# A change to a kernel

A Trainium2 kernel in raw Bass. Each change is traced through the code before it is run; then its result is given, and at the end why.

## The inputs

The reference program's inputs, by name, type and shape:

~~~text
L0_attn_a_x: float32 [4, 512, 256]
L0_attn_a_Wq: float32 [256, 1280]
L0_attn_a_Wdkv: float32 [256, 64]
L0_attn_a_Wkr: float32 [256, 64]
L0_attn_a_Wukv: float32 [64, 512]
L0_attn_a_Wo: float32 [256, 256]
L0_attn_b_residual: float32 [2, 256, 256]
L0_attn_b_W_in: float32 [256, 1344]
L0_attn_b_conv_w: float32 [768, 4]
L0_attn_b_conv_b: float32 [768]
L0_attn_b_A_log: float32 [64]
L0_attn_b_D: float32 [64]
L0_attn_b_dt_bias: float32 [64]
L0_attn_b_norm_w: float32 [512]
L0_attn_b_W_out: float32 [512, 256]
L0_attn_b_mup_vector: float32 [1344]
L0_ffn_W1: float32 [8, 256, 512]
L0_ffn_b1: float32 [8, 512]
L0_ffn_W2: float32 [8, 512, 512]
L0_ffn_b2: float32 [8, 512]
L0_ffn_W3: float32 [8, 512, 256]
L0_ffn_b3: float32 [8, 256]
L0_ffn_Wg: float32 [256, 8]
L0_ffn_bg: float32 [8]
~~~

## The kernel

This version passes the check below. Parts that the changes do not touch are left out, as marked.

~~~python
import itertools
from contextlib import ExitStack
import numpy as np
import concourse.bass as bass
from concourse import mybir
F32 = mybir.dt.float32
F16 = mybir.dt.float16
BF16 = mybir.dt.bfloat16
I32 = mybir.dt.int32
ALU = mybir.AluOpType
ACT = mybir.ActivationFunctionType
AX = mybir.AxisListType
ds = bass.ds
P = 128
B, S, D = 4, 512, 256
NT = B * S // P
# ... lines 17 to 34 left out
class Tensors:
    def __init__(self, nc, ctx, stage):
        self.nc, self.ctx, self.stage, self.sems = nc, ctx, stage, []
    def sb(self, name, shape, dt=F32):
        return self.ctx.enter_context(self.nc.sbuf_tensor(f"{self.stage}_{name}", shape, dt))
    def banks(self, n=8):
        return [self.ctx.enter_context(self.nc.psum_tensor(f"{self.stage}_bank{i}", [P, 512], F32)) for i in range(n)]
    def slab(self, name, size):
        self.sb(name + "_fit", [P, (-self.nc.sbuf_base) % 32 // 4 + 8])
        at = self.nc.sbuf_base + (-self.nc.sbuf_base) % 32
# ... lines 45 to 48 left out
    def sem(self, name):
        self.sems.append(self.ctx.enter_context(self.nc.semaphore(f"{self.stage}_{name}")))
        return self.sems[-1]
# ... lines 52 to 64 left out
def wait_alone(eng, sem, value, passed):
    eng.wait_ge(sem, value)
    eng.sem_inc(passed, 1)
class Chain:
    def __init__(self, eng, sem, passed=None):
        self.eng, self.sem, self.passed, self.base, self.n = eng, sem, passed, 0, 0
    def __call__(self, ins):
# ... lines 72 to 75 left out
        else:
            wait_alone(self.eng, self.sem, self.base + self.n, self.passed)
# ... lines 78 to 106 left out
def layer_norm_stage(nc, stage, X, XTh, XTl, identf, make_alongside):
    G = NT // TB
    with ExitStack() as ctx:
# ... lines 110 to 123 left out
        def _(dve):
            link = Chain(dve, ordered)
            def statistics(g):
# ... lines 127 to 132 left out
                dve.tensor_scalar(mv[:, tiles_of(g), 1], mv[:, tiles_of(g), 1], EPS, None, ALU.add).then_inc(var_ready, 1)
# ... lines 134 to 190 left out
        def _(pe):
            for g in range(G):
# ... lines 193 to 196 left out
                for k in range(KD):
                    for i in range(TB):
                        ins = pe.transpose(bank[g % 2 * KD + k][:, i * P:(i + 1) * P], ring[:, g % 2, i, k * P:(k + 1) * P],
                                           identf[:, :])
# ... lines 201 to 207 left out
def constants_stage(nc, x, cos, sin, X, identf, identb, upper_neg, cosT, sinT):
    with ExitStack() as ctx:
# ... lines 210 to 219 left out
        def _(pool):
            pool.memset(identf[:, :], 0.0).then_inc(cleared, 1)
            pool.memset(upper_neg[:, :], 0.0).then_inc(cleared, 1)
            pool.wait_ge(cleared, 2)
            pool.affine_select(out=identf[:, :], in_=identf[:, :], compare_op=ALU.not_equal, fill=1.0, base=0,
# ... lines 225 to 228 left out
            pool.tensor_copy(identb[:, :], identf[:, :]).then_inc(made, 1)
            pool.wait_ge(made, 3)
def attention_stage(nc, X, XTh, XTl, weights, identf, identb, upper_neg, cosT, sinT, ffn_w, split_w, nope, xn_rows):
# ... lines 232 to 235 left out
    with ExitStack() as ctx:
# ... lines 237 to 255 left out
        sem = t.sem
# ... lines 257 to 264 left out
        passed, zeros_made, rows_cleared, ones_made = sem("passed"), sem("zeros_made"), sem("rows_cleared"), sem("ones_made")
# ... lines 266 to 282 left out
        nth = {job: n for n, job in enumerate(done)}
        nth_second = {job: n for n, job in enumerate(j for j in done if j[0] != "lat")}
        turn = {job: n for n, job in enumerate(j for j in done if j[0] in ("pair", "kr"))}
# ... lines 286 to 293 left out
        def _(sp):
# ... lines 295 to 304 left out
            def put_nope(job):
# ... lines 306 to 309 left out
                for x, part in enumerate((qnh, qnl) if what == "qn" else (knh, knl)):
                    sp.dma_start(nope[what == "kn", x, :, :].rearrange("(t p) n -> p t n", p=P), part[:, :, :]).then_inc(nope_out[what], 16)
            def get_nope(job, half):
# ... lines 313 to 317 left out
                for r, x in enumerate((0, 0, 1) if what == "qn" else (0, 1, 0)):
# ... lines 319 to 322 left out
            def get_keys(b, half):
                heads = slice(half * NH // 2, (half + 1) * NH // 2)
                sp.wait_ge(rope_low, turn["kr", b] + 1)
                sp.dma_start(KB[0:DR, heads, :], krl[:, :].unsqueeze(1).broadcast_to([DR, NH // 2, S])).then_inc(nope_in[half], 16)
            def assemble(pr):
# ... lines 328 to 331 left out
                for x in range(2):
                    rows = slice(x * DR, (x + 1) * DR)
                    sp.dma_start(Q[0:DR, 2 * p + x, :, :], pair[rows, pr % 2, 0, :].unsqueeze(1).broadcast_to([DR, 2, S])
# ... lines 335 to 375 left out
        def _(pe):
# ... lines 377 to 387 left out
            def turn_output(b, k):
                for i in range(TB):
                    ins = pe.transpose(bank[k][:, i * P:(i + 1) * P], O[:, b % 2, i, k * P:(k + 1) * P], identf[:, :])
# ... lines 391 to 471 left out
            def transpose_probs(g, c):
# ... lines 473 to 477 left out
                for j in range(n // P):
                    ins = pe.transpose(bk[:, j * P:(j + 1) * P], prob[:, g % 2, at + j * P:at + (j + 1) * P], identf[:, :])
# ... lines 480 to 594 left out
        def _(dve):
# ... lines 596 to 610 left out
            def outputs(g):
                at = g % 2 * 2 * P
                return bank[7][:, at:at + TB * 2 * (DH + 1)].rearrange("p (i x d) -> p i x d", x=2, d=DH + 1)
            def invert_sums(g):
                dve.wait_ge(out_ready, g + 1)
                dve.reciprocal(rinv[:, :].unsqueeze(2), outputs(g)[:, :, 0, DH:DH + 1]).then_inc(inverted, 1)
                dve.tensor_copy(both[:, :, :], outputs(g)[:, :, 1, 0:DH]).then_inc(inverted, 1)
                dve.wait_ge(inverted, 3 * g + 2)
                dve.tensor_tensor(both[:, :, :], outputs(g)[:, :, 0, 0:DH], both[:, :, :], ALU.add).then_inc(inverted, 1)
            def normalise(g):
                b, h = divmod(g, NH)
                dve.wait_ge(inverted, 3 * g + 3)
                dve.tensor_tensor(O[:, b % 2, :, h * DH:(h + 1) * DH], both[:, :, :],
                                  rinv[:, :].unsqueeze(2).broadcast_to([P, TB, DH]), ALU.mult).then_inc(out_copied, 1)
            def drain(job, x):
# ... lines 626 to 642 left out
                elif what == "op":
                    xt = X[:, n * TB + 2 * x:n * TB + 2 * x + 2, :].rearrange("p i d -> p (i d)")
                    ins = dve.tensor_tensor(xt, bank[x][:, :], xt, ALU.add)
# ... lines 646 to 694 left out
        def _(pool):
            def sum_rope(job):
# ... lines 697 to 700 left out
                wait_alone(pool, first_drained, nth[job] + 1, passed)
                wait_alone(pool, second_drained, nth_second[job] + 1, passed)
                if r >= 2:
                    wait_alone(pool, rope_high, r - 1, passed)
                pool.tensor_tensor(rope[:, r % 2, :], turned[:, r % 2, 0, :], turned[:, r % 2, 1, :], ALU.add).then_inc(summed, 1)
            def low_rope(job):
# ... lines 707 to 710 left out
                wait_alone(pool, rope_high, r + 1, passed)
                if what == "kr":
                    if n:
                        for half in range(2):
                            wait_alone(pool, nope_in[half], HALF_IN * n, passed)
# ... lines 716 to 719 left out
            def high_piece(n):
                wait_alone(pool, piece_in[n % 2], 16 * (n // 2 + 1), passed)
                if n >= 2:
                    wait_alone(pool, piece_out[n % 2], 16 * (n // 2), passed)
                pool.tensor_copy(halves[:, n % 2, 0, :], piece[:, n % 2, :]).then_inc(piece_high, 1)
            def low_piece(n):
                wait_alone(pool, piece_high, n + 1, passed)
# ... lines 727 to 739 left out
def ffn_stage(nc, stage, ins, X, split_w, xn_rows, y_rows, row_moves, c, out):
    G, C = NT // TB, UNITS
    PAIR = TOPK * NT
    identf = c["identf"]
    with ExitStack() as ctx:
        t = Tensors(nc, ctx, stage)
        sb, sem = t.sb, t.sem
# ... lines 747 to 759 left out
        XTh, XTl = (t.at(n, [P, 2, KD, S], F16, second + i * 2 * KD * S * 2) for i, n in enumerate(("XTh", "XTl")))
# ... lines 761 to 768 left out
        tile_start, before, ones = sb("tile_start", [P, NTILE]), sb("before", [P, P], BF16), sb("ones", [P, P], BF16)
# ... lines 770 to 783 left out
        gate, total = sb("gate", [P, TOPK, NT]), sb("total", [P, NT])
# ... lines 785 to 823 left out
        def _(sp):
            sp.dma_start(wg[:, :, :], ins["L0_ffn_Wg"].rearrange("(k p) n -> p k n", p=P)).then_inc(loaded, 16)
            sp.dma_start(bg[:, :], ins["L0_ffn_bg"].unsqueeze(0).broadcast_to([P, NE])).then_inc(loaded, 16)
# ... lines 827 to 833 left out
            sp.dma_start(b3b[:, :, :], ins["L0_ffn_b3"].unsqueeze(0).broadcast_to([P, NE, D])).then_inc(biases, 16)
# ... lines 835 to 853 left out
        def _(pool):
# ... lines 855 to 900 left out
            for at, g in enumerate(BY_POOL):
                pool.wait_ge(weighed, at + 1)
                x = X[:, g * TB:(g + 1) * TB, :]
                pool.tensor_tensor(x, x, back[:, G + g, :, :], ALU.add).then_inc(summed, 1)
        @block.tensor
        def _(pe):
            def turn(g):
# ... lines 908 to 911 left out
                for k in range(KD):
                    for i in range(TB):
                        ins_ = pe.transpose(bank[g % 2 * KD + k][:, i * P:(i + 1) * P], XN[:, g * TB + i, k * P:(k + 1) * P],
                                            identf[:, :])
# ... lines 916 to 942 left out
            def transpose_in(j, par):
                pe.wait_ge(xs_loaded[par], 16 * units_of(j, par))
                for k in range(KD):
                    for a in range(units(j)):
                        at = k * width(j) + a * P
                        ins_ = pe.transpose(bank[0][:, at:at + P], xs[:, par, a, k * P:(k + 1) * P], identf[:, :])
# ... lines 949 to 1001 left out
        def _(act):
# ... lines 1003 to 1056 left out
            for g in BY_POOL:
                act.wait_ge(back_loaded[G + g], 16)
                for n in range(TB):
                    ins_ = act.activation(back[:, G + g, n, :], back[:, G + g, n, :], ACT.Copy,
                                          scale=gate[:, 1, g * TB + n:g * TB + n + 1])
# ... lines 1062 to 1069 left out
        def _(dve):
            link = Chain(dve, ordered)
            def statistics(g):
# ... lines 1073 to 1079 left out
                dve.tensor_scalar(mv[:, tiles_of, 1], mv[:, tiles_of, 1], EPS, None, ALU.add).then_inc(var_ready, 1)
# ... lines 1081 to 1110 left out
            wide = lambda a: a.unsqueeze(2).broadcast_to(grid)
            both_k = lambda a: a.unsqueeze(1).broadcast_to(two)
            dve.wait_ge(loaded, 32)
            dve.wait_ge(logits_ready, G)
            link(dve.tensor_tensor(logit[:, :, :], bank[4][:, 0:NT * NE].rearrange("p (n e) -> p n e", e=NE),
                                   bg[:, :].unsqueeze(1).broadcast_to(grid), ALU.add))
# ... lines 1117 to 1123 left out
            link(dve.scalar_tensor_tensor(rest[:, :, :], mask[:, 0, :, :], -1e30, logit[:, :, :], ALU.mult, ALU.add))
# ... lines 1125 to 1129 left out
            dve.tensor_tensor(both[:, :, :], mask[:, 0, :, :], mask[:, 1, :, :], ALU.add).then_inc(both_ready, 1)
# ... lines 1131 to 1134 left out
            link(dve.tensor_tensor_scan(flat(running), flat(keep), flat(counts), 0.0, ALU.mult, ALU.add))
            link(dve.tensor_scalar(filled_i[:, :], running[:, :, NT - 1], float(P - 1), None, ALU.add))
# ... lines 1137 to 1141 left out
            link(dve.tensor_tensor_scan(both_sizes(ends), both_sizes(apart), both_sizes(sizes), 0.0, ALU.mult, ALU.add))
            dve.tensor_tensor(running[:, :, :], running[:, :, :], counts[:, :, :], ALU.subtract)
            link(dve.scalar_tensor_tensor(ends[:, 1, :], ends[:, 0, NE - 1:NE].broadcast_to([P, NE]), float(WIDE * ST), ends[:, 1, :],
                                          ALU.max, ALU.add))
            link(dve.tensor_tensor(begin[:, :, :], ends[:, :, :], sizes[:, :, :], ALU.subtract))
            dve.tensor_tensor(jump[:, :], begin[:, 1, :], ends[:, 0, :], ALU.subtract)
            link(dve.tensor_tensor(running[:, :, :], running[:, :, :], begin[:, 0, :].unsqueeze(2).broadcast_to([P, NE, NT]), ALU.add))
            dve.wait_ge(ranks_ready, 2)
            link(dve.tensor_tensor(where[:, :, :], bank[5][:, 0:NT * NE].rearrange("p (n e) -> p n e", e=NE),
                                   running[:, :, :].rearrange("p e n -> p n e"), ALU.add))
            per_expert = lambda a: a.unsqueeze(1).broadcast_to(grid)
            link(dve.tensor_tensor(same[:, :, :], where[:, :, :], per_expert(ends[:, 0, :]), ALU.is_ge))
            link(dve.tensor_tensor(same[:, :, :], same[:, :, :], per_expert(jump[:, :]), ALU.mult))
            link(dve.tensor_tensor(where[:, :, :], where[:, :, :], same[:, :, :], ALU.add))
            link(dve.tensor_tensor(picked[:, :, :, :], mask[:, :, :, :], both_k(where[:, :, :]), ALU.mult))
            link(dve.tensor_reduce(slot_f[:, :].rearrange("p (k n) -> p k n", k=TOPK), picked[:, :, :, :], AX.X, ALU.add))
# ... lines 1158 to 1161 left out
            dve.tensor_tensor(at_col[:, :, :], cols16[:, :].unsqueeze(1).broadcast_to([P, PAIR, C]),
                              col_f[:, :].unsqueeze(2).broadcast_to([P, PAIR, C]), ALU.is_equal)
            link(dve.scalar_tensor_tensor(row_f[:, :], col_f[:, :], -float(P), slot_f[:, :], ALU.mult, ALU.add))
# ... lines 1165 to 1168 left out
            link(dve.tensor_tensor(past[:, :, :], tile_start[:, :].unsqueeze(2).broadcast_to(tiles_e),
                                   both_sizes(ends).unsqueeze(1).broadcast_to(tiles_e), ALU.is_ge))
            dve.wait_ge(index_ready, 1)
            dve.tensor_copy(from_rows[:, :], bank[7][:, 0:C]).then_inc(from_ready, 1)
            link(dve.tensor_reduce(tile_e[:, :], past[:, :, :], AX.X, ALU.add))
# ... lines 1174 to 1177 left out
            link(dve.tensor_tensor(place_f[:, :], second_f[:, :], bank[7][:, 0:C], ALU.add))
            link(dve.scalar_tensor_tensor(second_f[:, :], place_f[:, :], 0.0, spare_f[:, :], ALU.is_equal, ALU.mult))
            dve.tensor_tensor(to_rows[:, :], second_f[:, :], place_f[:, :], ALU.add).then_inc(to_ready, 1)
            dve.wait_ge(exp_ready, 1)
            dve.tensor_tensor(picked[:, :, :, :], mask[:, :, :, :], both_k(prob[:, :, :]), ALU.mult)
            link(dve.tensor_reduce(total[:, :], prob[:, :, :], AX.X, ALU.add))
            dve.reciprocal(total[:, :], total[:, :])
            link(dve.tensor_reduce(gate[:, :, :], picked[:, :, :, :], AX.X, ALU.add))
            link(dve.tensor_tensor(gate[:, :, :], gate[:, :, :], total[:, :].unsqueeze(1).broadcast_to([P, TOPK, NT]), ALU.mult))
# ... lines 1187 to 1201 left out
            def finish(j, par):
# ... lines 1203 to 1206 left out
                dve.tensor_tensor(y[:, par, 0:a, :], bank[5][:, 0:a * D].rearrange("p (a d) -> p a d", a=a),
                                  b3b[:, ds(e, 1), :].broadcast_to([P, a, D]), ALU.add).then_inc(y_ready, 1)
# ... lines 1209 to 1222 left out
            for at, (k, g) in enumerate(order):
# ... lines 1224 to 1228 left out
                for n in range(TB):
                    dve.scalar_tensor_tensor(X[:, g * TB + n, :], back[:, k * G + g, n, :], gate[:, k, g * TB + n:g * TB + n + 1],
                                             X[:, g * TB + n, :], ALU.mult, ALU.add).then_inc(added, 1)
SH, SP_, SS, SK = 64, 8, 128, 4
CH = 64
SD = SH * SP_
CONV = SD + 2 * SS
CB = CONV // P
PROJ = SD + CONV + SH
XB = SD // P
# ... lines 1239 to 1241 left out
class SsmWeights:
# ... lines 1243 to 1250 left out
    def sync(self, sp):
        ins, loaded = self.ins, self.loaded
        col = lambda name: ins["L0_attn_b_" + name].unsqueeze(1)
        sp.dma_start(self.w, ins["ssm_W_in"].rearrange("(k p) n -> p k n", p=P)).then_inc(self.w_loaded, 16)
        sp.dma_start(self.mup, ins["ssm_mup_vector"].unsqueeze(0).broadcast_to([P, PROJ])).then_inc(self.w_loaded, 16)
        for half in range(2):
            rows = slice(half * SH, (half + 1) * SH)
# ... lines 1258 to 1284 left out
def ssm_project_stage(nc, XTh, XTl, weights, outs, identf, b_rows):
    wih, wil, conv_w, conv_b, dt_bias, neg_a = weights[:-1]
    zs, skip, dtx, G, CT, FT, Etok, dec, piece = outs
    d_col = weights[-1]
    PAIRS = B // 2
    NC = PAIRS * S // CH
    ORDER = [XB, XB + 1] + list(range(XB))
    with ExitStack() as ctx:
        t = Tensors(nc, ctx, "proj")
        sb, sem = t.sb, t.sem
        taps = sb("taps", [P, 3, S])
        xc = sb("xc", [P, XB, S])
        bc = sb("bc", [P, S])
        wdh, wdl = sb("wdh", [P, KD, 3 * SH], F16), sb("wdl", [P, KD, 3 * SH], F16)
        hi16, lo16 = sb("hi16", [P, PAIRS, S], F16), sb("lo16", [P, PAIRS, S], F16)
        dtt = sb("dtt", [P, B, TB, SH])
# ... lines 1301 to 1304 left out
        three = lambda a, at: (a[:, last + at:last + at + 3, :].rearrange("p a n -> p (a n)").rearrange("p (c n) -> p c n", c=NC))
        u, e, dA, dT = two(zs, 0), two(zs, 2), two(zs, 2), two(skip, 0)
        suffix, ends, Ftok = [three(dtx, 0), three(skip, 1)], two(dtx, 0), starts[:, :]
        bank = t.banks()
        names = ("cleared wd_ready dt_psum dt_read dt_exp dt_u dt_done da_done ft_done suffix_done steps hi_done lo_done "
                 "conv_psum copied tapped silu z_psum z_done xt_psum xt_done b_psum b_done g_psum g_done "
                 "turn_psum turned pieces b_stored ordered pool_ordered passed").split()
# ... lines 1312 to 1314 left out
        half = lambda x: slice(x * CH, (x + 1) * CH)
        channels = identf[:, :].rearrange("p (g x n) -> p x g n", g=4, x=2)
        heads = identf[:, :].rearrange("p (b x h) -> p x b h", b=2, x=2)
        @block.tensor
        def _(pe):
# ... lines 1320 to 1323 left out
            for r in range(PAIRS):
                for bb in range(2):
                    b = 2 * r + bb
                    w = slice((1 - bb) * SH, (3 - bb) * SH)
# ... lines 1328 to 1339 left out
            def gate(b, c):
                pe.wait_ge(s["z_done"], b * XB + c + 1)
                for k in range(KD):
                    w = slice(c * P, (c + 1) * P)
                    ins = product3(pe, bank[3 + c % 2][:, :], (wih[:, k, w], wil[:, k, w]), (XTh[:, k, tok(b)], XTl[:, k, tok(b)]),
                                   k == 0, k == KD - 1)
                ins.then_inc(s["z_psum"], 1)
            def turn_b(b):
                pe.wait_ge(s["silu"], b * CB + 1)
                pe.wait_ge(s["g_done"], b + 1)
                for i in range(TB):
                    ins = pe.transpose(bank[7][:, i * P:(i + 1) * P], bc[:, i * P:(i + 1) * P], identf[:, :])
                ins.then_inc(s["b_psum"], 1)
            def multiply_g(b):
                pe.wait_ge(s["silu"], b * CB + 2)
                pe.wait_ge(s["b_done"], b + 1)
                for i in range(TB):
                    for par in range(2):
                        at = slice((2 * i + par) * CH, (2 * i + par + 1) * CH)
                        for x in range(2):
                            ins = pe.matmul(bank[7][half(x), at], bc[:, at], CT[:, b * TB + i, par * CH:(par + 1) * CH], start=True, stop=True)
                ins.then_inc(s["g_psum"], 1)
            def turn_x(b, late):
# ... lines 1363 to 1367 left out
                for i in (2 * late, 2 * late + 1):
                    pe.wait_ge(s["xt_done"], b * TB + i + 1)
                    for par in range(2):
                        for c in range(XB):
                            at = (par * XB + c) * CH
                            for x in range(2):
                                ins = pe.matmul(bank[5 + i % 2][half(x), at:at + CH], xc[:, c, i * P + par * CH:i * P + (par + 1) * CH],
                                                channels[:, x, :, :], start=True, stop=True)
                    ins.then_inc(s["xt_psum"], 1)
            def turn_by_heads(rows, before, chunks_read):
                pe.wait_ge(s["xt_done"], 2 + chunks_read)
                pe.wait_ge(s["turned"], before)
                for r in range(PAIRS):
                    for c in range(2 * TB):
                        for x in range(2):
                            ins = pe.matmul(bank[5 + r][half(x), c * CH:(c + 1) * CH], rows[:, r * S + c * CH:r * S + (c + 1) * CH],
                                            heads[:, x, :, :], start=True, stop=True)
                    ins.then_inc(s["turn_psum"], 1)
            def turn_carried():
                pe.wait_ge(s["turned"], PAIRS)
                for r in range(PAIRS):
                    for i in range(TB):
                        ins = pe.transpose(bank[5 + r][:, i * P:(i + 1) * P], FT[:, r, i * P:(i + 1) * P], identf[:, :])
                    ins.then_inc(s["turn_psum"], 1)
            def spread_ends(par):
                pe.wait_ge(s["turned"], (3 + par) * PAIRS)
                end = par * CH + CH - 1
                for r in range(PAIRS):
                    pe.matmul(bank[5 + r][:, :], identf[:, end:end + 1].broadcast_to([P, P]), Ftok[:, r * S:(r + 1) * S],
# ... lines 1397 to 1400 left out
            for b in range(B):
                for c in range(XB):
                    conv_block(b, c + 2)
                    gate(b, c)
# ... lines 1405 to 1429 left out
        def _(act):
# ... lines 1431 to 1459 left out
            def skipped(b, c):
# ... lines 1461 to 1465 left out
                act.activation(skip[:, b * XB + c, :], xc[:, c, :], ACT.Copy, scale=d_col[:, c:c + 1])
            def gate(b, i):
                act.wait_ge(s["z_psum"], b * TB + i + 1)
                if b == B - 1 and i == 0:
                    act.wait_ge(s["dt_done"], 1)
                if b == B - 1 and i == 2:
                    act.wait_ge(s["lo_done"], 1)
                    act.wait_ge(s["suffix_done"], 1)
                act.activation(zs[:, b * TB + i, :], bank[3 + i % 2][:, :], ACT.Silu).then_inc(s["z_done"], 1)
# ... lines 1475 to 1491 left out
            for N in range(NB):
# ... lines 1493 to 1502 left out
                if n < XB:
                    gate(b, n)
                if n == 0 and b:
                    skipped(b - 1, XB - 1)
# ... lines 1507 to 1533 left out
            skipped(B - 1, XB - 1)
# ... lines 1535 to 1538 left out
        def _(dve):
# ... lines 1540 to 1544 left out
            dve.tensor_copy(wdh[:, :, SH:2 * SH], wih[:, :, PROJ - SH:PROJ])
            dve.tensor_copy(wdl[:, :, SH:2 * SH], wil[:, :, PROJ - SH:PROJ]).then_inc(s["wd_ready"], 1)
            link(dve.memset(starts[:, :], 0.0))
            def sum_taps(b, n):
                dve.wait_ge(s["copied"], b * CB + n + 1)
                c, x, acc = ORDER[n], bank[n % 3], taps[:, n % 3, :]
                for back in range(1, SK):
                    w = conv_w[:, c, SK - 1 - back:SK - back]
                    ins = dve.scalar_tensor_tensor(acc[:, back:S], x[:, 0:S - back], w, acc[:, back:S], ALU.mult, ALU.add)
# ... lines 1554 to 1557 left out
            def softplus():
# ... lines 1559 to 1561 left out
                for term in LOG_SERIES[-2::-1]:
                    steps(dve.scalar_tensor_tensor(dT, dT, term, e, ALU.add, ALU.mult))
                    yield
                dve.wait_ge(s["dt_u"], 1)
                dve.tensor_tensor(dT, dT, u, ALU.add).then_inc(s["dt_done"], 1)
                yield
            def decays():
                first_steps = lambda a: a.rearrange("p (i n) -> p i n", n=CH)[:, :, 0:1]
# ... lines 1570 to 1574 left out
                dve.tensor_tensor_scan(FT[:, :, :].rearrange("p r n -> p (r n)"), dA, starts[:, :], 0.0, ALU.mult, ALU.add).then_inc(s["ft_done"], 1)
# ... lines 1576 to 1587 left out
        def _(pool):
            link = Chain(pool, s["pool_ordered"], s["passed"])
            pool.memset(suffix[0][:, :, CH - 1:], 1.0)
            wait_alone(pool, s["da_done"], 1, s["passed"])
            wait_alone(pool, s["turn_psum"], PAIRS, s["passed"])
            pool.memset(suffix[1][:, :, CH - 1:], 1.0)
            link(pool.tensor_copy(suffix[0][:, :, 0:CH - 1], dA.rearrange("p (c n) -> p c n", n=CH)[:, :, 1:CH]))
            for k in range(6):
                a, out = suffix[k % 2], suffix[1 - k % 2] if k < 5 else ends.rearrange("p (c n) -> p c n", n=CH)
                ins = pool.tensor_tensor(out[:, :, 0:CH], a[:, :, 0:CH], a[:, :, (1 << k):(1 << k) + CH], ALU.mult)
# ... lines 1598 to 1602 left out
            wait_alone(pool, s["turned"], PAIRS, s["passed"])
            def weigh(n):
                wait_alone(pool, s["xt_done"], n + 3, s["passed"])
                dt = dtt[:, :, :, :].rearrange("p b i h -> p (b i) h")[:, n, :]
                x = per_head(dtx[:, n, :])
                pool.tensor_tensor(x, x, dt.unsqueeze(2).broadcast_to([P, SH, SP_]), ALU.mult)
# ... lines 1609 to 1611 left out
        def _(sp):
# ... lines 1613 to 1615 left out
            def spread_halves(part, src):
                for r in range(PAIRS):
                    for bb in range(2):
                        sp.dma_start(piece[part * SH:(part + 1) * SH, 2 * r + bb, :], src[bb * SH:(bb + 1) * SH, r, :]).then_inc(s["pieces"], 16)
# ... lines 1620 to 1628 left out
def ssm_heads_stage(nc, ins, X, inputs, weights, identf, b_rows):
    zs, skip, dtx, G, CT, FT, Etok, dec, piece = inputs
    wo, ident8, picks, select, eps, windows = weights
    RING, WINDOWS, YB = 6, windows.shape[1], 3
    PAIRS_B, PAIRS_Q = SH // 2, SH // 2 // XB
    NP = B * PAIRS_B
    GROUP = 4 * SP_
    NC = 2 * TB
    with ExitStack() as ctx:
        t = Tensors(nc, ctx, "ssm")
        sb, sem = t.sb, t.sem
        L = sb("L", [P, RING - B // 2, S])
        slots = [L[:, n, :] for n in range(RING - B // 2)] + [FT[:, r, :] for r in range(B // 2)]
# ... lines 1642 to 1648 stand in the diff
        Y = ctx.enter_context(nc.psum_tensor("ssm_Y", [P, YB, NC, CH], F32))
        U = ctx.enter_context(nc.psum_tensor("ssm_U", [P, 2, S], F32))
        bank = t.banks(3)
# ... lines 1652 to 1660 stand in the diff
        loaded, hot_made, picks_made, more_picks = sem("loaded"), sem("hot_made"), sem("picks_made"), sem("more_picks")
        ident_made, cleared, eps_made, select_made = sem("ident_made"), sem("cleared"), sem("eps_made"), sem("select_made")
# ... lines 1663 to 1669 stand in the diff
        grown = U[:, :, 0:SD // 2].rearrange("p x (k n) -> p k x n", n=2 * SP_)
        by_halves = lambda a: a.rearrange("p (k x n) -> p k x n", x=2, n=2 * SP_)
        def place(m):
# ... lines 1673 to 1683 stand in the diff
        @block.sync
        def _(sp):
            def load_b(b):
                if b >= 2:
                    sp.wait_ge(upd_psum, (b - 1) * (NC - 1))
                for x in range(2):
                    sp.dma_start(Bt[half(x), b % 2, :, :], b_rows[b].rearrange("(c t) n -> t c n", t=CH)).then_inc(bt_loaded[b % 2], 16)
            load_b(0)
            sp.dma_start(wo[:, :, :], ins["ssm_W_out"].rearrange("(k p) n -> p k n", p=P)).then_inc(loaded, 16)
            sp.dma_start(norm_w[:, :], ins["ssm_norm_w"].rearrange("(c p) -> p c", p=P),
# ... lines 1694 to 1697 left out
        def _(pe):
            used = {"update": 0, "inter": 0, "decay": 0, "squares": 0, "output": 0}
            def third_free():
                pe.wait_ge(decay_kept, used["decay"])
                pe.wait_ge(ss_read, used["squares"])
                pe.wait_ge(added, used["output"])
            def fourth_free():
                pe.wait_ge(state_done, used["update"])
                pe.wait_ge(inter_read, used["inter"])
                pe.wait_ge(added, used["output"])
            def spread(p):
                b, m = divmod(p, PAIRS_B)
                if p >= 2:
                    pe.wait_ge(scan_done, p - 1)
                if p in (0, 4):
                    pe.wait_ge(picks_made, p // 4 + 1)
                if p == SH // 4:
                    pe.wait_ge(more_picks, 1)
                q, group, h = place(m)
                pe.matmul(bank[p % 2][:, :], picks[:, q * PAIRS_Q + group * 2 + h, :], piece[:, b, :], start=True, stop=True).then_inc(bc_ready, 1)
            def multiply(p):
# ... lines 1719 to 1726 stand in the diff
                    for n in range(2):
# ... lines 1728 to 1734 stand in the diff
                if c == 0:
                    pe.wait_ge(bt_loaded[b % 2], (b // 2 + 1) * 32)
                pe.wait_ge(edtx_done, b * TB + i + 1)
                fourth_free()
                for x in range(2):
                    ins = pe.matmul(U[:, x, 0:SD // 2], Bt[half(x), b % 2, c, :], edtx[half(x), (b * TB + i) % 2, par, :], start=True, stop=True)
                ins.then_inc(upd_psum, 1)
                used["update"] += 1
            def carry(b, q):
# ... lines 1744 to 1747 left out
                pe.matmul(bank[2][:, :], select[:, b % 2 * XB + q, :], FTh[:, b // 2, :], start=True, stop=False)
                pe.matmul(bank[2][:, :], select[:, b % 2 * XB + q, :], FTl[:, b // 2, :], start=False, stop=True).then_inc(decay_psum, 1)
                pe.wait_ge(state_done, (NC - 1) * (b + 1))
                fourth_free()
                for c in range(NC - 1):
                    i, par = divmod(c + 1, 2)
                    ins = pe.matmul(U[:, 1, c * CH:(c + 1) * CH], states[:, c, q * P:(q + 1) * P],
                                    CT[:, b * TB + i, par * CH:(par + 1) * CH], start=True, stop=True)
# ... lines 1756 to 1761 stand in the diff
                third_free()
                for i in range(TB):
                    ins = pe.matmul(bank[2][:, i:i + 1], square[:, b * XB + q, i * P:(i + 1) * P], ones[:, :], start=True, stop=True)
                ins.then_inc(ss_psum, 1)
                used["squares"] += 1
            def project(b, i):
                pe.wait_ge(wo_scaled, 1)
                pe.wait_ge(gated, b * XB + XB)
                if i % 2 == 0:
                    third_free() if i == 0 else fourth_free()
                for c in range(XB):
                    ins = pe.matmul((bank[2] if i < 2 else U[:, 1, :])[:, i % 2 * D:(i % 2 + 1) * D], skip[:, b * XB + c, i * P:(i + 1) * P],
                                    wo[:, c, :], start=c == 0, stop=c == XB - 1)
                ins.then_inc(out_psum, 1)
            spread(0)
            spread(1)
# ... lines 1778 to 1791 stand in the diff
                if p - TB in outputs:
                    used["output"] += 2
        @block.scalar
        def _(act):
            def window(p):
                b, m = divmod(p, PAIRS_B)
                if p >= WINDOWS:
                    act.wait_ge(y_done, (p - WINDOWS) // 2 + 1)
                q, group, h = place(m)
                at = (q * PAIRS_Q + group * 2 + h) * SP_
                chunks = dtx[:, b * TB:(b + 1) * TB, :].rearrange("p i (a d) -> p (i a) d", a=2)
                for x in range(2):
                    ins = act.activation(windows[half(x), p % WINDOWS, :, (2 * x + h) * SP_:(2 * x + h + 1) * SP_],
                                         chunks[half(x), :, at:at + SP_], ACT.Copy)
                ins.then_inc(window_done, 1)
            def keep_decay(b, q):
# ... lines 1808 to 1814 stand in the diff
                act.wait_ge(gated, n + 1)
                act.activation(square[:, n, :], skip[:, n, :], ACT.Square).then_inc(sq_done, 1)
            def root(b):
                act.wait_ge(eps_made, 1)
                act.wait_ge(ss_read, (b + 1) * XB)
                if b:
                    act.wait_ge(rstd_done, b)
                act.activation(sd[:, :], ssum[:, :], ACT.Sqrt, scale=1.0 / SD, bias=eps[:, :]).then_inc(sd_done, 1)
# ... lines 1823 to 1825 left out
            act.wait_ge(hot_made, 1)
            act.activation(pick(SH // 4, SH // 2), hot(SH // 4, SH // 2), ACT.Copy, scale=UNSCALE).then_inc(more_picks, 1)
            act.activation(FTh[:, :, :], FT[:, :, :], ACT.Copy, scale=1.0 / UNSCALE).then_inc(ft_high, 1)
            for p in range(LAST):
                if WINDOWS <= p < NP:
                    window(p)
                if p == 2:
                    for bb in range(2):
                        for x in range(2):
                            at = bb * SH + x * SH // 2
                            ins = act.activation(
                                select[:, bb * XB:(bb + 1) * XB, :].rearrange("p q (g x h r) -> p x (q g) h r", x=2, h=2, r=SP_)[:, x, :, :, :],
                                identf[:, at:at + SH // 2].rearrange("p (k h) -> p k h", h=2).unsqueeze(3).broadcast_to([P, 16, 2, SP_]),
                                ACT.Copy, scale=UNSCALE)
# ... lines 1840 to 1852 stand in the diff
                rows = slice(par * CH, (par + 1) * CH)
                dve.tensor_copy(ident8[rows, :].rearrange("p (c n) -> p c n", n=CH),
                                identf[rows, rows].unsqueeze(1).broadcast_to([CH, 2 * TB, CH])).then_inc(ident_made, 1)
            dve.tensor_scalar(pick(4, SH // 4), hot(4, SH // 4), UNSCALE, None, ALU.mult).then_inc(picks_made, 1)
            dve.memset(ones[:, :], 1.0).then_inc(ones_done, 1)
            dve.memset(ssum[:, :], 0.0).then_inc(sum_cleared, 1)
            dve.wait_ge(ident_made, 2)
# ... lines 1860 to 1862 left out
            def scale_out_weights():
                dve.wait_ge(loaded, 32)
                for c in range(XB):
                    last = dve.tensor_scalar(wo[:, c, :], wo[:, c, :], norm_w[:, c:c + 1], None, ALU.mult)
                last.then_inc(wo_scaled, 1)
            def scan(p):
                dve.wait_ge(bc_ready, p + 1)
                if p >= RING:
                    dve.wait_ge(y_done, (p - RING) // 2 + 1)
                dve.tensor_tensor_scan(slots[p % RING], bank[p % 2][:, :], ident8[:, :], 0.0, ALU.mult,
                                       ALU.add).then_inc(scan_done, 1)
            def fade(b, c):
                v = b * (NC - 1) + c
# ... lines 1876 to 1878 left out
            def take_update(b, c):
                v = b * (NC - 1) + c
                dve.wait_ge(upd_psum, v + 1)
                if c == 0:
                    if b:
                        dve.wait_ge(inter_psum, b * XB)
                    dve.tensor_copy(by_halves(states[:, 0, :]), grown).then_inc(state_done, 1)
                else:
                    dve.wait_ge(faded, b * (NC - 2) + c)
                    dve.tensor_tensor(by_halves(states[:, c, :]), by_halves(states[:, c, :]), grown, ALU.add).then_inc(state_done, 1)
            def read_inter(b, q):
                n = b * XB + q
# ... lines 1891 to 1901 stand in the diff
                dve.wait_ge(sum_cleared, b + 1)
                if q:
                    dve.wait_ge(ss_read, n)
                dve.tensor_tensor(ssum[:, :], ssum[:, :], bank[2][:, 0:TB], ALU.add).then_inc(ss_read, 1)
            def invert_root(b):
                dve.wait_ge(sd_done, b + 1)
                if b:
# ... lines 1909 to 1911 left out
            def add_output(b, half):
                dve.wait_ge(rstd_done, b + 1)
                dve.wait_ge(out_psum, TB * b + 2 * half + 2)
                for i in range(2):
                    at = 2 * half + i
                    x = X[:, b * TB + at, :]
                    ins = dve.scalar_tensor_tensor(x, (bank[2] if half == 0 else U[:, 1, :])[:, i * D:(i + 1) * D], rstd[:, at:at + 1], x, ALU.mult, ALU.add)
                ins.then_inc(added, 1)
            for p in range(LAST):
                if p < NP:
                    scan(p)
                if p == 3:
                    split_decays()
                if p == 5:
                    scale_out_weights()
                if p - 1 in updates:
                    take_update(*updates[p - 1])
                if p in updates and updates[p][1]:
                    fade(*updates[p])
# ... lines 1931 to 1945 stand in the diff
                b = p // PAIRS_B
                wait_alone(pool, scan_done, p + 1, passed)
                pool.tensor_tensor(slots[p % RING], slots[p % RING], G[:, b, :], ALU.mult).then_inc(mult_done, 1)
            def weigh(b, i):
                n = b * TB + i
                if n >= 2:
# ... lines 1952 to 1965 stand in the diff
            weigh(0, 1)
            for p in range(LAST):
                if p < NP:
                    mult(p)
                if p + 2 in updates and updates[p + 2][1] % 2 == 0:
# ... lines 1971 to 1980 stand in the diff
        inputs = (t.sb("zs", [P, B * XB, S]), t.sb("skip", [P, B * XB, S]), t.sb("dtx", [P, NT, SD]),
                  t.sb("G", [P, B, S]), t.sb("CT", [P, NT, P]),
                  t.sb("FT", [P, B // 2, S]), t.sb("Etok", [P, B, TB, SH]), t.sb("dec", [P, B, 2 * TB - 1, SH]),
                  t.sb("piece", [2 * SH, B, S], F16))
        with ExitStack() as inner:
            t = Tensors(nc, inner, "ssmi")
            XTh, XTl = t.sb("XTh", [P, KD, B * S], F16), t.sb("XTl", [P, KD, B * S], F16)
            weights = (t.sb("wih", [P, KD, PROJ], F16), t.sb("wil", [P, KD, PROJ], F16), t.sb("conv_w", [P, CB, SK]),
                       t.sb("conv_b", [P, CB]), t.sb("dt_bias", [P, 1]), t.sb("neg_a", [P, 1]), t.sb("d_col", [P, XB]))
            scratch = inputs[0][:, 0:NT // 2, :].rearrange("p a n -> p (a n)")
            layer_norm_stage(nc, "ln2", X, XTh, XTl, c["identf"], lambda t: SsmWeights(t, ins, scratch, *weights))
            ssm_project_stage(nc, XTh, XTl, weights, inputs, c["identf"], b_rows)
        t = Tensors(nc, ctx, "ssmh")
        weights = (t.sb("wo", [P, XB, D]), t.sb("ident8", [P, S]), t.sb("picks", [P, SH // 2, P], F16),
                   t.sb("select", [P, 2 * XB, P], F16), t.sb("eps", [P, 1]), t.sb("windows", [P, 4, 2 * TB, 4 * SP_]))
        ssm_heads_stage(nc, ins, X, inputs, weights, c["identf"], b_rows)
def attention_layer(nc, ins, X, c, ffn_w, split_w, nope, xn_rows):
    with ExitStack() as ctx:
# ... lines 1999 to 2001 left out
        constants_stage(nc, ins["x"], ins["cos"], ins["sin"], X, c["identf"], identb, upper_neg, cosT, sinT)
# ... lines 2003 to 2010 left out
        layer_norm_stage(nc, "ln0", X, XTh, XTl, c["identf"], lambda t: SplitWeights(t, parts))
        attention_stage(nc, X, XTh, XTl, (wr, wt, wx, wu, wo), c["identf"], identb, upper_neg, cosT, sinT, ffn_w,
                        split_w, nope, xn_rows)
def build(nc, ins, out):
    with ExitStack() as ctx:
        t = Tensors(nc, ctx, "main")
        X = t.sb("X", [P, NT, D])
        c = {"identf": t.sb("identf", [P, P])}
# ... lines 2019 to 2024 left out
        nope = nc.dram_tensor("nope", [2, 2, NH * DH, S], F16, kind="Internal").ap()
# ... lines 2026 to 2035 left out
def attention_weights(Wq, Wdkv, Wkr, Wukv):
# ... lines 2037 to 2041 left out
    mixed = np.concatenate([nope, Wdkv, Wkr, Wkr, swap(Wkr), swap(Wkr)], axis=1)
    up = Wukv.reshape(LAT, NH, 2, DH).transpose(0, 2, 1, 3).reshape(LAT, 2 * NH * DH)
    return {"att_turned": turned, "att_mixed": mixed, "att_up": up}
def ssm_weights(W_in, conv_w, conv_b, D, norm_w, W_out, mup_vector):
    W_in, conv_w, conv_b, D, norm_w, W_out, mup_vector = (np.asarray(w) for w in (W_in, conv_w, conv_b, D, norm_w, W_out, mup_vector))
# ... lines 2047 to 2049 left out
    return {"ssm_W_in": W_in[:, proj], "ssm_mup_vector": mup_vector[proj], "ssm_conv_w": conv_w[conv], "ssm_conv_b": conv_b[conv],
            "ssm_d": np.repeat(D, SP_)[rows], "ssm_norm_w": norm_w[rows], "ssm_W_out": W_out[rows]}
# ... lines 2052 to 2055 left out
def kernel(**inputs):
# ... lines 2057 to 2061 left out
    arrays |= ssm_weights(*(inputs[f"L0_attn_b_{n}"] for n in ("W_in", "conv_w", "conv_b", "D", "norm_w", "W_out", "mup_vector")))
# ... lines 2063 to 2073 left out
~~~

## The check

Each version is built for the chip and then run in the instruction-level simulator with its race detector on. The run must end, and the outputs must be finite and agree with the reference within bounds. A version can fail by a data race, a semaphore race, a deadlock, NaN or inf, wrong values, a read of memory that it has not written, or a refusal by the build. The simulator fills memory that was never written with NaN and refuses most reads of bytes that still belong to an earlier tile.

## Change 1, to the kernel above

~~~diff
--- before.py
+++ after.py
@@ -1642,7 +1642,7 @@
         Bt = sb("Bt", [P, 2, NC, P])
         edtx, states = sb("edtx", [P, 2, 2, SD // 2]), sb("states", [P, NC - 1, SD])
         carried = sb("carried", [P, S - CH])
-        norm_w, one_hot = sb("norm_w", [P, XB]), sb("one_hot", [P, SH])
+        norm_w, one_hot = sb("norm_w", [P, XB]), carried[:, 0:SH]
         FTh, FTl = sb("FTh", [P, B // 2, S], F16), sb("FTl", [P, B // 2, S], F16)
         square, ones = zs, sb("ones", [P, 1])
         ssum, sd, rstd = sb("ssum", [P, TB]), sb("sd", [P, TB]), sb("rstd", [P, TB])
@@ -1652,9 +1652,10 @@
         bc_ready, scan_done, mult_done, window_done, y_done = (sem(n) for n in ("bc_ready", "scan_done", "mult_done",
                                                                                 "window_done", "y_done"))
         edtx_done, upd_psum, faded, state_done = (sem(n) for n in ("edtx_done", "upd_psum", "faded", "state_done"))
-        decay_psum, decay_kept, inter_psum, inter_read, mixed = (sem(n) for n in ("decay_psum", "decay_kept", "inter_psum",
-                                                                                  "inter_read", "mixed"))
-        y_read, gated, sq_done, ss_psum, ss_read = (sem(n) for n in ("y_read", "gated", "sq_done", "ss_psum", "ss_read"))
+        decay_psum, decay_kept, inter_psum, inter_read, skip_added = (sem(n) for n in ("decay_psum", "decay_kept", "inter_psum",
+                                                                                  "inter_read", "skip_added"))
+        carried_added = sem("carried_added")
+        gated, sq_done, ss_psum, ss_read = (sem(n) for n in ("gated", "sq_done", "ss_psum", "ss_read"))
         sd_done, rstd_done, out_psum, added = (sem(n) for n in ("sd_done", "rstd_done", "out_psum", "added"))
         ones_done, sum_cleared, passed = sem("ones_done"), sem("sum_cleared"), sem("passed")
         bt_loaded = [sem(f"bt_loaded{i}") for i in range(2)]
@@ -1663,7 +1664,7 @@
         ft_high, ft_low, wo_scaled = sem("ft_high"), sem("ft_low"), sem("wo_scaled")
         block = t.block()
         pick = lambda h0, h1: picks[:, h0:h1, :].rearrange("p h (a n) -> p h a n", a=2)
-        hot = lambda h0, h1: (one_hot[:, :].rearrange("p (a h) -> p h a", a=2)[:, h0:h1, :].unsqueeze(3)
+        hot = lambda h0, h1: (one_hot.rearrange("p (a h) -> p h a", a=2)[:, h0:h1, :].unsqueeze(3)
                               .broadcast_to([P, h1 - h0, 2, CH]))
         per_head = lambda a: a.rearrange("p (h q) -> p h q", q=SP_)
         wide = lambda a: a.unsqueeze(2).broadcast_to([P, SH, SP_])
@@ -1673,11 +1674,13 @@
             q, at = divmod(m, PAIRS_Q)
             return q, at // 4 * 2 + at % 2, at // 2 % 2
         updates = {c: (0, c) for c in range(NC - 1)}
-        inters = {8 + 2 * q: (0, q) for q in range(XB)}
+        inters = {at: (0, q) for q, at in enumerate((7, 10, 13, 15))}
         for b in range(1, B):
-            updates |= {PAIRS_B * (b - 1) + 17 + 2 * c: (b, c) for c in range(NC - 1)}
-            inters |= {PAIRS_B * b + 2 * q - 1: (b, q) for q in range(XB)}
-        finishes = {PAIRS_B * b + at: (b, q) for b in range(B) for q, at in enumerate((12, 20, 28, 36) if b + 1 < B else (12, 20, 28, 35))}
+            updates |= {PAIRS_B * (b - 1) + 16 + 2 * c: (b, c) for c in range(NC - 1)}
+            inters |= {PAIRS_B * b + at: (b, q) for q, at in enumerate((-2, 2, 6, 10))}
+        finishes = {PAIRS_B * b + at: (b, q) for b in range(B)
+                    for q, at in enumerate((13 if b == 0 else 11, 19, 27, 35 if b + 1 < B else 34))}
+        opens = {0: 0, 1: 1, 4: 2, 14: 3} | {PAIRS_Q * (n - 2) + 4: n for n in range(XB, B * XB)}
         outputs = {PAIRS_B * b + (42 if b + 1 < B else 41): b for b in range(B)}
         LAST = NP + 16
         half = lambda x: slice(x * CH, (x + 1) * CH)
@@ -1719,8 +1722,6 @@
                 b, m = divmod(p, PAIRS_B)
                 q, _, h = place(m)
                 at = b * XB + q
-                if m % PAIRS_Q == 0 and at >= YB:
-                    pe.wait_ge(y_read, at - YB + 1)
                 pe.wait_ge(window_done, p + 2)
                 pe.wait_ge(mult_done, p + 2)
                 for c in range(NC):
@@ -1728,7 +1729,7 @@
                         group = place(m + n)[1]
                         ins = pe.matmul(Y[group * GROUP:(group + 1) * GROUP, at % YB, c, :],
                                         windows[:, (p + n) % WINDOWS, c, :],
-                                        slots[(p + n) % RING][:, c * CH:(c + 1) * CH], start=h == 0 and c == 0, stop=h == 1 and c == NC - 1)
+                                        slots[(p + n) % RING][:, c * CH:(c + 1) * CH], start=False, stop=at > 0 and m % PAIRS_Q == PAIRS_Q - 2 and c == NC - 1)
                 ins.then_inc(y_done, 1)
             def update(b, c):
                 i, par = divmod(c, 2)
@@ -1756,6 +1757,16 @@
                 ins.then_inc(inter_psum, 1)
                 used["decay"] += 1
                 used["inter"] += 1
+            def open_block(n):
+                if n >= YB:
+                    pe.wait_ge(gated, n - YB + 1)
+                pe.matmul(Y[:, n % YB, :, :].rearrange("p c n -> p (c n)"), identf[:, :], skip[:, n, :], start=True,
+                          stop=False).then_inc(skip_added, 1)
+            def add_carried(b, q):
+                n = b * XB + q
+                pe.wait_ge(inter_read, n + 1)
+                pe.matmul(Y[:, n % YB, 1:, :].rearrange("p c n -> p (c n)"), identf[:, :], carried[:, :], start=False,
+                          stop=n == 0).then_inc(carried_added, 1)
             def sum_squares(b, q):
                 pe.wait_ge(ones_done, 1)
                 pe.wait_ge(sq_done, b * XB + q + 1)
@@ -1778,14 +1789,18 @@
             for p in range(LAST):
                 if p + 2 < NP:
                     spread(p + 2)
-                if 4 <= p <= NP + 2 and p % 2 == 0:
-                    multiply(p - 4)
+                if p in opens:
+                    open_block(opens[p])
+                if 3 <= p <= NP + 1 and p % 2:
+                    multiply(p - 3)
                 if p in updates:
                     update(*updates[p])
                 if p in inters:
                     carry(*inters[p])
-                if p - 3 in finishes:
-                    sum_squares(*finishes[p - 3])
+                if p - 3 in inters:
+                    add_carried(*inters[p - 3])
+                if p - 4 in finishes:
+                    sum_squares(*finishes[p - 4])
                 for i in range(TB):
                     if p - 1 - i in outputs:
                         project(outputs[p - 1 - i], i)
@@ -1808,7 +1823,7 @@
                 n = b * XB + q
                 act.wait_ge(decay_psum, n + 1)
                 if n:
-                    act.wait_ge(mixed, n)
+                    act.wait_ge(carried_added, n)
                 act.activation(carried[:, :], bank[2][:, CH:], ACT.Copy).then_inc(decay_kept, 1)
             def square_up(b, q):
                 n = b * XB + q
@@ -1840,13 +1855,13 @@
                     ins.then_inc(select_made, 1)
                 if p in inters:
                     keep_decay(*inters[p])
-                if p - 2 in finishes:
-                    square_up(*finishes[p - 2])
+                if p - 1 in finishes:
+                    square_up(*finishes[p - 1])
                 if p in outputs:
                     root(outputs[p])
         @block.vector
         def _(dve):
-            dve.tensor_tensor(one_hot[:, :], identf[:, 0:SH], identf[:, SH:], ALU.add).then_inc(hot_made, 1)
+            dve.tensor_tensor(one_hot, identf[:, 0:SH], identf[:, SH:], ALU.add).then_inc(hot_made, 1)
             dve.wait_ge(hot_made, 1)
             dve.tensor_scalar(pick(0, 4), hot(0, 4), UNSCALE, None, ALU.mult).then_inc(picks_made, 1)
             for par in range(2):
@@ -1891,11 +1906,11 @@
                 dve.wait_ge(inter_psum, n + 1)
                 dve.wait_ge(decay_kept, n + 1)
                 dve.tensor_tensor(carried[:, :], U[:, 1, 0:S - CH], carried[:, :], ALU.mult).then_inc(inter_read, 1)
-            def read_block(b, q):
+            def gate_block(b, q):
                 n = b * XB + q
                 dve.wait_ge(y_done, (b * PAIRS_B + (q + 1) * PAIRS_Q) // 2)
-                dve.wait_ge(mixed, n + 1)
-                dve.tensor_tensor(skip[:, n, :], Y[:, n % YB, :, :].rearrange("p c n -> p (c n)"), skip[:, n, :], ALU.add).then_inc(y_read, 1)
+                dve.wait_ge(carried_added, n + 1)
+                dve.tensor_tensor(skip[:, n, :], Y[:, n % YB, :, :].rearrange("p c n -> p (c n)"), zs[:, n, :], ALU.mult).then_inc(gated, 1)
             def read_squares(b, q):
                 n = b * XB + q
                 dve.wait_ge(ss_psum, n + 1)
@@ -1931,15 +1946,15 @@
                 if p - 2 in inters:
                     read_inter(*inters[p - 2])
                 if p in finishes:
-                    read_block(*finishes[p])
-                if p - 5 in finishes:
-                    read_squares(*finishes[p - 5])
+                    gate_block(*finishes[p])
+                if p - 6 in finishes:
+                    read_squares(*finishes[p - 6])
                 if p - 1 in outputs:
                     invert_root(outputs[p - 1])
-                if p - 4 in outputs:
-                    add_output(outputs[p - 4], 0)
-                if p - 6 in outputs:
-                    add_output(outputs[p - 6], 1)
+                if p - 3 in outputs:
+                    add_output(outputs[p - 3], 0)
+                if p - 5 in outputs:
+                    add_output(outputs[p - 5], 1)
         @block.gpsimd
         def _(pool):
             def mult(p):
@@ -1952,14 +1967,6 @@
                     wait_alone(pool, upd_psum, min((n - 2) // TB * (NC - 1) + 2 * ((n - 2) % TB) + 2, ((n - 2) // TB + 1) * (NC - 1)), passed)
                 pool.tensor_tensor(per_head(edtx[:, n % 2, :, :].rearrange("p a d -> p (a d)")), per_head(dtx[:, n, :]), wide(Etok[:, b, i, :]),
                                    ALU.mult).then_inc(edtx_done, 1)
-            def mix(b, q):
-                n = b * XB + q
-                wait_alone(pool, inter_read, n + 1, passed)
-                pool.tensor_tensor(skip[:, n, CH:], skip[:, n, CH:], carried[:, :], ALU.add).then_inc(mixed, 1)
-            def gate(b, q):
-                n = b * XB + q
-                wait_alone(pool, y_read, n + 1, passed)
-                pool.tensor_tensor(skip[:, n, :], skip[:, n, :], zs[:, n, :], ALU.mult).then_inc(gated, 1)
             pool.memset(windows[:, :, :, :], 0.0).then_inc(cleared, 1)
             pool.memset(eps[:, :], EPS).then_inc(eps_made, 1)
             weigh(0, 0)
@@ -1971,10 +1978,6 @@
                     b, c = updates[p + 2]
                     if (b, c) != (0, 0) and (b, c) != (0, 2):
                         weigh(b, c // 2)
-                if p - 3 in inters:
-                    mix(*inters[p - 3])
-                if p - 1 in finishes:
-                    gate(*finishes[p - 1])
 def ssm_layer(nc, ins, X, c, b_rows):
     with ExitStack() as ctx:
         t = Tensors(nc, ctx, "ssml")
~~~

### Trace

1. The diff, hunk by hunk.
 - `one_hot` becomes `carried[:, 0:SH]`, 64 columns of `carried` [128, 448]; `hot` and the DVE `tensor_tensor` drop the `[:, :]`.
 - Semaphores `mixed` and `y_read` go; `skip_added` and `carried_added` come.
 - Tables: `inters` for batch 0 becomes 7, 10, 13, 15. For b >= 1 it becomes 32b-2, +2, +6, +10. `updates` for b >= 1 move to 32(b-1)+16+2c. `finishes` move, and `opens` is new.
 - `multiply` loses its `y_read` wait and uses `start=False` with a new `stop`.
 - `open_block` and `add_carried` are new PE identity matmuls into the Y banks.
 - The PE loop calls `multiply(p - 3)` on odd p, `open_block`, `add_carried` at p-3 in `inters`, and `sum_squares` one trip later.
 - ACT: `keep_decay` waits on `carried_added`; `square_up` runs at p-1.
 - DVE: `gate_block` multiplies Y by `zs` into `skip` and increments `gated`; other offsets shift.
 - Pool: `mix` and `gate` are removed, with their waits on `inter_read` and `y_read`.

2. Constants. SH=64, SP_=8, so SD=512, XB=4, PAIRS_B=32, PAIRS_Q=8, NC=8, TB=4 (512/128) and GROUP=32. Y is 3 × 8 × 64 fp32, which is three banks, one per `n % YB`.

3. Can ACT write `carried` while `one_hot` is still being read? DVE writes it first, then `hot_made` covers the DVE and ACT readers. The last DVE read increments `picks_made` to 2. PE waits for that in `spread(4)`, issued in trip 2, before `carry(0, 0)` in trip 7. `keep_decay` waits on `decay_psum` from that carry, so the DVE reads precede the overwrite. The ACT read (`more_picks`) sits on ACT's own queue, which the Trainium skill describes as strict FIFO, ahead of `window(5)`, whose increment PE waits for in `multiply(4)` (`window_done >= 6`) before that carry.

4. Y accumulation. `open_block(n)` writes all 512 columns and 128 partitions with `start=True`, so the written-bits of the bank are cleared and then set. The `multiply` and `add_carried` matmuls with `start=False` then add. In the block order, n=0 opens in trip 0, multiplies in trips 3, 5, 7, 9 and adds carried in trip 10. n=1 opens in 1, adds in 13 and multiplies in 11 to 17. n=2 opens in 4, and n=3 opens in 14. Each opening precedes its adds. For n=7: open 44, carry 42, add 45. For n=15: open 108, carry 106, add 109. All hold.

5. `stop` for n > 0 is set only in the last multiply, which by `place` covers groups 2 and 3, partitions 64-127. Is the missing stop on partitions 0-63 harmful? The Trainium skill says the last-matmul flag has no observable effect, so values are unaffected. What the check might ask of a missing `stop` is not printed.

6. Reuse of a Y bank. `open_block(3)` in trip 14 waits `gated >= 1`, supplied by `gate_block(0, 0)` in DVE trip 13. That in turn waits `y_done >= 4` (multiplies 0, 2, 4, 6, the last in trip 9) and `carried_added >= 1` (trip 10). No cycle there.

7. First carries, by count. Carry(0,0) in PE trip 7 needs `state_done >= 7`; the DVE takes update (0,6) in trip 7. ACT `keep_decay(0,0)` has no `carried_added` wait. DVE `read_inter(0,0)` in trip 9 raises `inter_read` to 1. Carry(0,1) in trip 10 finds `inter_read >= 1`, and `add_carried(0,0)` follows in the same trip: `carried_added` = 1. ACT `keep_decay(0,1)` needs exactly 1, so it runs. DVE trip 12 makes `inter_read` = 2.

8. Middle: trip 13. Carry(0,2) needs `inter_read >= 2`, which is met. Then `add_carried(0,1)` makes `carried_added` = 2. ACT `keep_decay(0,2)` needs 2, so it runs, and `read_inter(0,2)` in DVE trip 15 makes `inter_read` = 3.

9. Trip 15: the gap from 13 to 15 is two trips, while `add_carried` trails by three. Carry(0,3) waits `inter_read >= 3`, met by step 8, and issues. `used["inter"]` is now 4 and `decay_psum` reaches 4. `add_carried(0,2)` has not been issued; it belongs to trip 16, since 16-3 = 13.

10. Trip 16 on PE: the order is `spread`, `open_block`, `multiply`, `update`, `carry`, `add_carried`. `updates` now contains 32·0+16+0 = 16 for (1,0). So `update(1, 0)` comes before `add_carried(0, 2)`. Its `fourth_free()` runs `pe.wait_ge(inter_read, used["inter"])`, that is `inter_read >= 4`. Who supplies the fourth?
 - Only `read_inter(0, 3)` on the DVE (trip 17), which first needs `dve.wait_ge(decay_kept, n + 1)` = 4.
 - `decay_kept` = 4 comes only from ACT `keep_decay(0, 3)`, which has `act.wait_ge(carried_added, n)` with n = 3.
 - `carried_added` = 3 comes only from `add_carried(0, 2)`, behind the blocked wait on PE.
 The semaphore stands at 2. PE waits on DVE, DVE on ACT, ACT on PE.

11. Could something break this cycle? The waits sit in PE's one instruction stream, in program order, so `add_carried(0,2)` cannot pass the wait. No other printed line increments `carried_added`, `decay_kept` or `inter_read`. In the old form the fourth `keep_decay` waited on `mixed`, which the Pool supplied from its own stream, so PE was not in that loop. The hidden lines 1744-1747 can only add waits to a carry; they cannot supply the increment.

12. Later batches, briefly: their carries stand four trips apart (30, 34, 38, 42), so `add_carried` at +3 precedes the next `keep_decay`. Update (2,0) at 48 comes after `add_carried(1,3)` at 45. Only the 13/15/16 spacing of batch 0 closes the cycle.

13. Weighing. The aliased `one_hot`, the wait before the bank reuse in trip 14 and the order of the openings and adds hold as counted. The cycle at trip 16 does not depend on timing: it is met on every schedule, before any output of this stage is produced. The forecast is that PE, ACT and DVE will stop waiting on one another.

Verdict before the run: it deadlocks (chance of passing: 3 in 100).

### Result

The version deadlocked.

~~~text
DeadlockException: Deadlock detected!
simulate(): machine quiescent with 17 timeline(s) still parked — deadlock:
  core 0 I-16607: parked on SemWait { wait: SyncWait { sync_type: semaphore, id: 160, ant_name: Some("ssm_upd_psum"), wait_mode: sem_ge_imm, wait_value: Some(14), wait_reg: None }, receive_overhead_ns: 0 }
  core 0 I-16898: parked on SemWait { wait: SyncWait { sync_type: semaphore, id: 154, ant_name: Some("ssm_inter_read"), wait_mode: sem_ge_imm, wait_value: Some(4), wait_reg: None }, receive_overhead_ns: 12 }
  core 0 I-18841: parked on SemWait { wait: SyncWait { sync_type: semaphore, id: 152, ant_name: Some("ssm_carried_added"), wait_mode: sem_ge_imm, wait_value: Some(3), wait_reg: None }, receive_overhead_ns: 8 }
[cut]
~~~

## Why change 1 failed

Another version passed the same check. Against the failing version:

~~~diff
--- before.py
+++ after.py
@@ -1729,7 +1729,7 @@
                         group = place(m + n)[1]
                         ins = pe.matmul(Y[group * GROUP:(group + 1) * GROUP, at % YB, c, :],
                                         windows[:, (p + n) % WINDOWS, c, :],
-                                        slots[(p + n) % RING][:, c * CH:(c + 1) * CH], start=False, stop=at > 0 and m % PAIRS_Q == PAIRS_Q - 2 and c == NC - 1)
+                                        slots[(p + n) % RING][:, c * CH:(c + 1) * CH], start=False, stop=at > 0 and h == 1 and c == NC - 1)
                 ins.then_inc(y_done, 1)
             def update(b, c):
                 i, par = divmod(c, 2)
@@ -1791,14 +1791,14 @@
                     spread(p + 2)
                 if p in opens:
                     open_block(opens[p])
+                if p - 3 in inters:
+                    add_carried(*inters[p - 3])
                 if 3 <= p <= NP + 1 and p % 2:
                     multiply(p - 3)
                 if p in updates:
                     update(*updates[p])
                 if p in inters:
                     carry(*inters[p])
-                if p - 3 in inters:
-                    add_carried(*inters[p - 3])
                 if p - 4 in finishes:
                     sum_squares(*finishes[p - 4])
                 for i in range(TB):
@@ -1939,12 +1939,12 @@
                     split_decays()
                 if p == 5:
                     scale_out_weights()
+                if p - 2 in inters:
+                    read_inter(*inters[p - 2])
                 if p - 1 in updates:
                     take_update(*updates[p - 1])
                 if p in updates and updates[p][1]:
                     fade(*updates[p])
-                if p - 2 in inters:
-                    read_inter(*inters[p - 2])
                 if p in finishes:
                     gate_block(*finishes[p])
                 if p - 6 in finishes:
~~~

Two wait cycles close around PE trip 16, on every schedule. `update(1, 0)` now falls at 16, one trip after `carry(0, 3)`, so `fourth_free()` waits `inter_read >= 4` (printed for I-16898, likely this wait) while `inter_read` is 3.

First cycle: `add_carried(0, 2)` stands later in trip 16, so `carried_added` stays 2. ACT `keep_decay(0, 3)` waits for 3 (printed for I-18841), `decay_kept` never reaches 4, and `read_inter(0, 3)` cannot finish.

Second cycle: in DVE trip 17 `take_update(1, 0)` comes before `read_inter(0, 3)`. It waits `upd_psum >= 8`; 7 updates are done, and the eighth is the one PE holds back. The printed `upd_psum` wait for 14 is likely the SP's `load_b(3)`, a bystander. The list is cut, so the DVE's parked wait is not shown.

Hunk 2 issues `add_carried` before `update`; hunk 3 puts `read_inter` before `take_update`. By trace each alone leaves the other cycle (not run). Together they cure it. The rule comes from the code: each engine's waits stand in program order, and the missing increments come from instructions behind them. A chip would hang too (not run): the Trainium skill names an unsatisfiable set of semaphore waits as a cause of hangs.

The trace in hindsight. Step 10 decided it: the waits `inter_read >= 4` on PE and `carried_added >= 3` on ACT match the message, which prints no current values. It found only one of two cycles.

Step 10 is incomplete in "which first needs `dve.wait_ge(decay_kept, n + 1)` = 4": `take_update(1, 0)` precedes it in DVE trip 17 and waits `upd_psum >= 8`, with 7 reached. Its "DVE on ACT" is therefore false: by trace the DVE parks at `take_update(1, 0)` and waits on PE, and does not reach the `decay_kept` wait. Step 12 is false in "Only the 13/15/16 spacing of batch 0 closes the cycle": 15/16 alone closes a second one through the DVE.

The passing version keeps the `one_hot` alias of step 3, so the simulator accepts it. Step 5's missing `stop` is changed in the repair; no run shows whether it mattered. No verdict step rested on left-out lines.

To carry over. When a static schedule moves two jobs to adjacent trips, or moves a producer onto the engine that waits, write out each engine's calls within that trip in order, and check every wait for an increment queued behind it. After finding one cycle, trace the other engines' queues for a second.
